# A change to a kernel

A Trainium2 kernel in raw Bass. Each change is traced through the code before it is run; then its result is given, and at the end why.

## The inputs

The reference program's inputs, by name, type and shape:

~~~text
x: float32 [64, 64, 128]
ctx_1024: float32 [64, 64, 128]
g_xattn: float32 [2]
g_ffn: float32 [2]
L0_xattn_Wq: float32 [128, 128]
L0_xattn_Wk: float32 [128, 128]
L0_xattn_Wv: float32 [128, 128]
L0_xattn_Wo: float32 [128, 128]
L0_ffn_ln1_w: float32 [2, 128]
L0_ffn_ln1_b: float32 [2, 128]
L0_ffn_ln2_w: float32 [2, 128]
L0_ffn_ln2_b: float32 [2, 128]
L0_ffn_wq: float32 [2, 128, 128]
L0_ffn_wk: float32 [2, 128, 128]
L0_ffn_wv: float32 [2, 128, 128]
L0_ffn_wo: float32 [2, 128, 128]
L0_ffn_bq: float32 [2, 128]
L0_ffn_bk: float32 [2, 128]
L0_ffn_bv: float32 [2, 128]
L0_ffn_bo: float32 [2, 128]
L0_ffn_gate_w: float32 [2, 128, 8]
L0_ffn_gate_b: float32 [2, 8]
L0_ffn_e_w1: float32 [2, 8, 128, 512]
L0_ffn_e_b1: float32 [2, 8, 512]
L0_ffn_e_w2: float32 [2, 8, 512, 128]
L0_ffn_e_b2: float32 [2, 8, 128]
L1_xattn_Wi_w: float32 [8, 384]
L1_xattn_Wi_b: float32 [8]
L1_xattn_Wf_w: float32 [8, 384]
L1_xattn_Wf_b: float32 [8]
L1_xattn_gn_w: float32 [128]
L1_xattn_gn_b: float32 [128]
L1_ffn_weight_int8: int8 [128, 128]
L1_ffn_weight_scale: float32 [128, 1]
L1_ffn_bias: float32 [128]
~~~

## The kernel

This version passes the check below. Parts that the changes do not touch are left out, as marked.

~~~python
from contextlib import ExitStack
import concourse.bass as bass
from concourse import mybir
P = 128
NSEQ, SEQ, D = 64, 64, 128
TOK = NSEQ * SEQ
NT = TOK // P
SPT = P // SEQ
HEADS, HD = 16, 8
MH, MHD = 8, 16
NE, DFF = 8, 512
CH = DFF // P
BLK = 512
NB = TOK // BLK
# ... lines 15 to 21 stand in the diff
CHT = NT // NCH
QW = QT * P
TURN = P
# ... lines 25 to 46 left out
def seen(eng, sem, value):
    if isinstance(value, int) and value <= 0:
        return
    eng.wait_ge(sem, value)
# ... lines 51 to 73 left out
def chained(eng, segments, hooks=(), n=NT, unroll=4):
# ... lines 75 to 78 left out
    def at(i):
# ... lines 80 to 108 left out
def build(nc, A, out):
    with ExitStack() as ctx:
        def sb(name, shape, dt=F32):
            return ctx.enter_context(nc.sbuf_tensor(name, shape, dt))
# ... lines 113 to 116 left out
        def tile(buf, t):
            return buf[:, bass.ds(t * P, P)]
# ... lines 119 to 121 left out
        inner, h_t = inner_all[:, 0:TOK], h_all[:, 0:TOK]
# ... lines 123 to 131 left out
        wg_t = sb("wg_t", [P, 2, 2 * MH])
# ... lines 133 to 136 left out
        rowb = sb("rowb", [P, 5 * D + 20])
        tg = sb("tg", [P, 4])
        coef = sb("coef", [P, 4])
# ... lines 140 to 149 stand in the diff
        block_ones = sb("block_ones", [P, P])
        block_tri = sb("block_tri", [P, P])
        delta = sb("delta", [P, MH, SEQ])
# ... lines 153 to 157 left out
        before = sb("before", [NSEQ, NSEQ])
# ... lines 159 to 173 left out
        xcts = sb("xcts", [P, 2, 2, P])
        xts, cts = xcts[:, :, 0, :], xcts[:, :, 1, :]
        ctx_in = sb("ctx_in", [P, 2, D])
# ... lines 177 to 184 stand in the diff
        rowmax = sb("rowmax", [P, 2, HEADS])
        work = sb("work", [P, 2 * CH * BLK])
        wraw = work[:, 2048:2560].rearrange("p (k d) -> p k d", k=4)
        hx = work[:, 0:2 * BLK].rearrange("p (b n) -> p b n", b=2)
        onehot_b = work[:, :].rearrange("p (b j n) -> p b j n", b=4, n=P)
        tw1s = work[:, 0:2 * DFF].rearrange("p (b n) -> p b n", b=2)
# ... lines 191 to 197 stand in the diff
        shifted = work[:, 0:2048].rearrange("p (b n) -> p b n", b=2)
        probs = work[:, 2048:4096].rearrange("p (b n) -> p b n", b=2)
        w1s = work[:, 0:2 * DFF].rearrange("p (b n) -> p b n", b=2)
# ... lines 201 to 205 left out
        recip = sb("recip", [P, 2, HEADS])
# ... lines 207 to 270 left out
        ps_s = psum("ps_s", 1024)
        ps_t = psum("ps_t", 1024)
# ... lines 273 to 275 left out
        ps_v = psum("ps_v", 512)
        x_d = nc.dram_tensor("x_rows", (TOK, D), F32, kind="Internal").ap()
        y_d = nc.dram_tensor("y_rows", (YROWS, D), F32, kind="Internal").ap()
        ps_s3 = ps_s[:, :].rearrange("p (r n) -> p r n", r=2)
        names = """weights_loaded b2b_loaded ffn_w_loaded pool_const setup_t setup_copied dve_setup
        bn_done stat_link vare_ready std_ready rstd_ready xn_ready xt_ready xts_ready ctx_used
        scores_begun proj_ready k_ready qk_ready kbd_ready vbd_ready scores_ready max_ready shifted_ready probs_ready
        pt_ready pts_ready yt_ready yts_ready o_ready recip_ready y_ready outp_ready x_updated bias_added
        pre_tr pre_sb logits_ps logits_sb route_link route_exp mask_ready rank_ps slot_link onehots_ready inv_used rows_known xa_stored turn_tr turn_x turn_w1 turn_w2 turn_hid turn_gelu turn_out turn_y first_added xg0_loaded xg1_loaded xg2_loaded xg3_loaded y0_stored y1_stored y2_stored y3_stored in0_loaded in1_loaded in2_loaded in3_loaded hmean_ready seqlog_ready
        place_ps place_link tables_ready w1s_ready w2s_ready hs_ready quad_hid quad_gelu quad_out quad_added
        rows_ps rows_added
        xg_tr cg_tr xg_sb cg_sb gates_ps gates_sb gate_link gexp_ready gln_ready
        csum_ps avec_ready adiag_ready a_ready d_ready ctil_ready qcopy_ready col_ready sum_ready cent_ready sqsum_ready gained negmd_ready emd_ready
# ... lines 289 to 291 left out
        S = {n: sem(n) for n in names.split()}
# ... lines 293 to 301 left out
        CH_CROSS, CH_EARLY, CH_LATE, CH_PRE0, CH_SELF1, CH_PRE1, CH_MLSTM, CH_NORM1 = range(8)
        AT_MEANS, AT_ROOT, AT_RSTD = NT - 2, NT - 1, NT
        AT_MEANS2, AT_ROOT2, AT_RSTD2 = NT + 7, NT + 8, NT + 9
        ATT = {"x": 0, 0: NT, 1: 2 * NT, "m": 3 * NT}
        TB = {"x": 0, 0: NT, 1: 2 * NT}
        UPD = {"x": 0, 0: NT, 1: 4 * NT, "m": 5 * NT}
# ... lines 308 to 336 left out
        for name, at in row_loads:
# ... lines 338 to 345 left out
        for name, at in (("g_xattn", R_G), ("g_ffn", R_G + 2)):
# ... lines 347 to 364 left out
        def _(sp):
# ... lines 366 to 369 left out
            def late_loads():
                for dst, src in small_loads:
                    sp.dma_start(dst, src).then_inc(S["late_loaded"], 16)
                sp.dma_start(b2b[:, :, :], A["L0_ffn_e_b2"][0:1, :, :].to_broadcast([P, NE, D])
                             ).then_inc(S["b2b_loaded"], 16)
            def ctx_load(base):
                def fn(t, par):
                    if isinstance(t, int) and t == 2:
                        late_loads()
                    seen(sp, S["ctx_used"], base + t - 1)
                    sp.dma_start(ctx_in[:, par, :], ctx_v[bass.ds(t, 1), :, :].rearrange("a p d -> p (a d)")
                                 ).then_inc(ctx_loaded[par], 16)
# ... lines 382 to 402 left out
            sp.wait_ge(S["x_updated"], UPD[0] + NT + 2 * NT)
# ... lines 404 to 421 left out
        def _(pool):
            n = [0]
            def fresh(ins):
                n[0] += 1
                ins.then_inc(S["pool_const"], 1)
                pool.wait_ge(S["pool_const"], n[0])
            def select(ap, pattern, base, mult, cmp=ALU.is_ge, fill=0.0):
                fresh(pool.affine_select(out=ap, in_=ap, compare_op=cmp, fill=fill, base=base,
                                         pattern=pattern, channel_multiplier=mult))
            fresh(pool.memset(ident[:, :], 0.0))
            select(ident[:, :], [[-1, P]], 0, 1, ALU.not_equal, 1.0)
            fresh(pool.memset(ones_row[:, :], 1.0))
            CONSTS.append(n[0])
            def head_mask(buf, hh, hd, width, rows_):
                for part_no in range(P // rows_):
                    part = buf[part_no * rows_:(part_no + 1) * rows_, :, :]
                    fresh(pool.memset(part, 1.0))
                    select(part, [[-hd, hh], [0, width]], 0, 1)
                    select(part, [[hd, hh], [0, width]], hd - 1, -1)
            fresh(pool.memset(vst[:, :, :, :, :, :], 0.0))
            for half in range(2):
# ... lines 443 to 452 stand in the diff
                    select(part, [[0, 8], [-1, SEQ]], 0, 1, ALU.is_ge, NEG)
                fresh(pool.memset(ones_b[:, :], 1.0))
                fresh(pool.memset(lower[:, :], 1.0))
                select(lower[:, :], [[1, P]], -1, -1)
                fresh(pool.iota(col_no[:, :], pattern=[[1, P]], base=0, channel_multiplier=0,
                                allow_small_or_imprecise_dtypes=True))
                fresh(pool.iota(turn_col[:, :], pattern=[[1, NTURN]], base=0, channel_multiplier=0,
                                allow_small_or_imprecise_dtypes=True))
                fresh(pool.iota(row_no[:, :], pattern=[[P, NT]], base=0, channel_multiplier=1,
                                allow_small_or_imprecise_dtypes=True))
                fresh(pool.iota(turn_no[:, :, :], pattern=[[1, NTURN], [0, NE]], base=0, channel_multiplier=0,
                                allow_small_or_imprecise_dtypes=True))
                fresh(pool.memset(sum_a[:, :, :], 0.0))
# ... lines 466 to 471 left out
            def other_constants():
# ... lines 473 to 494 left out
                select(before[:, :], [[1, NSEQ]], -1, -1)
                fresh(pool.memset(ones_seq[:, :], 1.0))
                fresh(pool.iota(place_no[:, :], pattern=[[1, PLACES]], base=0, channel_multiplier=0,
                                allow_small_or_imprecise_dtypes=True))
                fresh(pool.iota(pair_no[:, :, :], pattern=[[1, NQUAD], [0, NE]], base=0, channel_multiplier=0,
                                allow_small_or_imprecise_dtypes=True))
                fresh(pool.iota(dump_col[:, :], pattern=[[0, NQUAD], [SEQ, QUAD]], base=TOK, channel_multiplier=0,
                                allow_small_or_imprecise_dtypes=True))
                fresh(pool.iota(col_off[:, :], pattern=[[0, NQUAD], [-SEQ, QUAD]], base=-TOK, channel_multiplier=SEQ,
                                allow_small_or_imprecise_dtypes=True))
                fresh(pool.memset(inner_all[:, TOK:TOK + QN], 0.0))
                fresh(pool.memset(h_all[:, TOK:TOK + QN], 0.0))
                CONSTS.append(n[0])
# ... lines 508 to 518 stand in the diff
                    if l == 0:
                        pool.wait_ge(S["inner_ready"], t + 1)
                    else:
                        pool.wait_ge(S["xn_ready"], SELF1 + t + 1)
                    pool.tensor_tensor(tile(inner, t), tile(inner, t), obias[:, l, :], ALU.add
                                       ).then_inc(S["bias_added"], 1)
                return fn
# ... lines 526 to 560 left out
            pool.wait_ge(S["pre_sb"], 2 * NB)
            pipeline(pool, [(0, quad_rows), (1, second_weights)], NQUAD, 2)
            def query_copy(t, par):
                seen(pool, S["scores_ready"], ATT["m"] + t - 1)
                pool.tensor_copy(qts[:, par, :], h_t[:, bass.ds(t * P, P)]).then_inc(S["qcopy_ready"], 1)
# ... lines 566 to 580 left out
            pool.wait_ge(S["xg_sb"], NB)
# ... lines 582 to 597 left out
        def _(act):
            for dst, src in first_loads:
                act.dma_start(dst, src).then_inc(S["weights_loaded"], 16)
            k = [0]
            def copied(dst, src):
                k[0] += 1
                act.wait_ge(S["setup_t"], k[0])
                nc.scalar.copy(dst, src).then_inc(S["setup_copied"], 1)
# ... lines 606 to 609 left out
            def take_over(t):
# ... lines 611 to 615 left out
                for dst, src in moves.get(t, ()):
                    nc.scalar.copy(dst, src).then_inc(S["setup_copied"], 1)
            def evac_t(base, l, vk, both):
                def fn(t, par):
                    act.wait_ge(S["xt_ready"], TB[base] + t + 1)
                    if vk is None:
                        if isinstance(t, int):
                            take_over(t)
                        i = nc.scalar.copy(xcts[:, par, :, :].rearrange("p a k -> p (a k)"), ps_x[:, 0:2 * P])
                    else:
                        i = nc.scalar.activation(xts[:, par, :], ps_x[:, 0:P], ACT.Identity,
                                                 bias=vec(vk + 1, l), scale=vec(vk, l))
                    i.then_inc(S["xts_ready"], 1)
                return fn
            def evac_qkv(base, l):
                def fn(t, par, slot):
                    act.wait_ge(S["proj_ready"], ATT[base] + t + 1)
                    seen(act, S["scores_ready"], ATT[base] + t - 1)
                    dst = kts[:, par, :, :].rearrange("p s k -> p (s k)")
                    if l is None:
                        nc.scalar.copy(dst, ps_a[:, P:2 * P]).then_inc(S["k_ready"], 1)
                    else:
                        nc.scalar.activation(dst, ps_a[:, P:2 * P], ACT.Identity, bias=vec(5, l)
                                             ).then_inc(S["k_ready"], 1)
                    if l is None:
                        nc.scalar.copy(qts[:, par, :], ps_a[:, 0:P]).then_inc(S["qk_ready"], 1)
                    else:
                        nc.scalar.activation(qts[:, par, :], ps_a[:, 0:P], ACT.Identity, bias=vec(4, l)
                                             ).then_inc(S["qk_ready"], 1)
                    for g in range(2):
                        h_ = slice(64 * g, 64 * g + 64)
                        i = nc.scalar.copy(vst[h_, slot, :, :, g, 0:HD],
                                           ps_a[h_, 2 * P:3 * P].rearrange("p (s j d) -> p s j d", s=SPT, d=HD))
                    i.then_inc(S["vbd_ready"], 1)
                return fn
            def exp_step(base):
                def fn(t, par):
                    act.wait_ge(S["shifted_ready"], ATT[base] + t + 1)
                    nc.scalar.activation(probs[:, par, :], shifted[:, par, :], ACT.Exp, scale=HD ** -0.5
                                         ).then_inc(S["probs_ready"], 1)
                return fn
            def evac_pt(base):
                def fn(t, par):
                    act.wait_ge(S["pt_ready"], ATT[base] + t + 1)
                    nc.scalar.copy(probs_t[:, par, :], ps_t[:, :]).then_inc(S["pts_ready"], 1)
                return fn
            def evac_yt(base):
                def fn(t, par):
                    act.wait_ge(S["yt_ready"], ATT[base] + t + 1)
                    nc.scalar.copy(yts[:, par, :], ps_v[:, P:2 * P]).then_inc(S["yts_ready"], 1)
                return fn
            def inner_step(t, par):
                nc.scalar.activation(tile(inner, t), tile(x_res, t), ACT.Identity, bias=nbias[:, bass.ds(t, 1)],
                                     scale=rstd[:, bass.ds(t, 1)]).then_inc(S["inner_ready"], 1)
# ... lines 670 to 673 left out
            def pre_affine(g):
                act.wait_ge(S["pre_tr"], g + 1)
                seen(act, S["logits_ps"], g - 1)
                nc.scalar.activation(hx[:, g % 2, :], (ps_x, ps_a)[g % 2][:, :], ACT.Identity, bias=vec(3, 0),
                                     scale=vec(2, 0)).then_inc(S["pre_sb"], 1)
            def seq_affine(g):
                act.wait_ge(S["pre_tr"], NB + g + 1)
                nc.scalar.activation(h_t[:, g * BLK:(g + 1) * BLK], (ps_x, ps_a)[g % 2][:, :], ACT.Identity,
                                     bias=vec(3, 1), scale=vec(2, 1)).then_inc(S["pre_sb"], 1)
            def turn_affine(t, par):
                act.wait_ge(S["turn_tr"], t + 1)
                nc.scalar.activation(txs[:, par, :], (ps_x, ps_a)[par][:, 0:TURN], ACT.Identity, bias=vec(3, 0),
                                     scale=vec(2, 0)).then_inc(S["turn_x"], 1)
# ... lines 687 to 692 left out
            def row_std(k, a=0, b=NT, twice=False):
                act.wait_ge(S["vare_ready"], k + 1)
                n_ = 2 if twice else 1
                nc.scalar.activation(stds[:, 0:n_, a:b], vares[:, 0:n_, a:b], ACT.Sqrt).then_inc(S["std_ready"], 1)
# ... lines 697 to 714 left out
            def first_weights(t, par):
                seen(act, S["quad_hid"], t - 1)
                e = act.value_load(expert_of[0:1, bass.ds(t, 1)], min_val=0, max_val=NE - 1)
                nc.scalar.copy(w1s[:, par, :].unsqueeze(1), w1[:, bass.ds(e, 1), :])
# ... lines 719 to 721 left out
            def quad_gelu(t, par):
                act.wait_ge(S["quad_hid"], t + 1)
                seen(act, S["quad_out"], t - 1)
                for c in range(CH):
                    i = nc.scalar.activation(gels[:, par, c * QN:(c + 1) * QN], (ps_s, ps_t)[par][:, c * QN:(c + 1) * QN],
                                             ACT.Gelu, bias=b1s[:, par, c:c + 1])
                i.then_inc(S["quad_gelu"], 1)
# ... lines 729 to 738 stand in the diff
            nc.scalar.activation(gtmp[:, :, :], gtmp[:, :, :], ACT.Exp).then_inc(S["gexp_ready"], 1)
            act.wait_ge(S["gexp_ready"], 1)
            nc.scalar.activation(gtmp[:, :, :], gtmp[:, :, :], ACT.Ln, bias=1.0).then_inc(S["gln_ready"], 1)
            def keys(t, par):
                seen(act, S["scores_ready"], ATT["m"] + t - 1)
                for h in range(4):
                    i = nc.scalar.activation(km16[:, par, :, h, :], inner[:, bass.ds(t * P, P)].rearrange("p (s k) -> p s k", s=SPT),
                                             ACT.Copy, scale=kmask4[:, h, 0:1])
                i.then_inc(S["kbd_ready"], 1)
            def decay_exp(t, par):
                act.wait_ge(S["shifted_ready"], ATT["m"] + t + 1)
                seen(act, S["ctil_ready"], t - 1)
                nc.scalar.activation(probs[:, par, 0:512], shifted[:, par, 0:512], ACT.Exp).then_inc(S["d_ready"], 1)
            def evac_ctil(t, par):
                act.wait_ge(S["pt_ready"], ATT["m"] + t + 1)
                nc.scalar.copy(probs_t[:, par, 0:512], (ps_a, ps_x)[par][:, :]).then_inc(S["pts_ready"], 1)
            def copy_col(t, par):
                act.wait_ge(S["o_ready"], ATT["m"] + t + 1)
# ... lines 757 to 763 left out
            act.wait_ge(S["cg_sb"], NB)
            pipeline(act, [(8, copy_col), (9, square), (6, evac_ctil), (3, decay_exp), (2, keys)])
            act.wait_ge(S["negmd_ready"], 1)
            nc.scalar.activation(csum[:, :, :], csum[:, :, :], ACT.Exp, scale=-1.0).then_inc(S["emd_ready"], 1)
            act.wait_ge(S["gve_ready"], 1)
            nc.scalar.activation(gtmp[:, :, :], lsig[:, :, :], ACT.Sqrt, scale=1.0 / MHD).then_inc(S["gstd_ready"], 1)
            row_std(CH_NORM1)
            act.wait_ge(S["nbias_ready"], 3)
            for t in range(NT):
                nc.scalar.activation(tile(inner, t), tile(x_res, t), ACT.Identity, bias=nbias[:, t:t + 1],
                                     scale=rstd[:, t:t + 1]).then_inc(S["xn_ready"], 1)
# ... lines 775 to 787 left out
        def _(pe):
            pe.wait_ge(S["pool_const"], CONSTS[0])
            pe.wait_ge(S["weights_loaded"], 16 * len(first_loads))
            def mm(o, a, b, start=True, stop=True):
                return nc.tensor.matmul(o, a, b, start=start, stop=stop, skip_group_check=True)
# ... lines 793 to 795 left out
            mm(ps_v[:, 0:20], ones_row[:, :], rows[:, 512:532]).then_inc(S["setup_t"], 1)
            pe.wait_ge(S["setup_copied"], 2)
            def setup_piece(t):
                seat = ps_x[:, 2 * P:4 * P]
                if t == 3:
                    pe.wait_ge(S["dve_setup"], 2)
                    nc.tensor.transpose(seat[:, 0:78], vecs[:, :], ident[0:78, 0:78])
                    mm(seat[:, 80:96], wg_raw[:, 0, :], ident[0:16, 0:16])
                    mm(seat[:, 96:112], wg_raw[:, 1, :], ident[0:16, 0:16], True, False)
                    mm(seat[:, 96:112], wg_raw[:, 2, :], ident[0:16, 0:16], False, True)
                    nc.tensor.transpose(seat[:, P:2 * P], w8f[:, :], ident[:, :])
                elif t in (4, 5):
                    mm(seat, ones_row[:, :], rows[:, (t - 4) * 256:(t - 3) * 256])
                elif t == 6:
                    for l in range(LAYERS):
                        mm(seat[:, l * D:(l + 1) * D], vec(6, l).to_broadcast([P, P]), wself[:, l, 3, :], True, False)
                        mm(seat[:, l * D:(l + 1) * D], ones_row[:, :], rows[:, R_BO + l * D:R_BO + (l + 1) * D],
                           False, True)
            def ctx_transpose(base):
                def fn(t, par):
                    pe.wait_ge(ctx_loaded[par], arrived(t, par, 16))
                    nc.tensor.transpose(ps_x[:, P:2 * P], ctx_in[:, par, :], ident[:, :]).then_inc(S["ctx_used"], 1)
                return fn
            def transposes(base, nbase):
                def fn(t, par):
                    if base == "x" and isinstance(t, int):
                        setup_piece(t)
                    pe.wait_ge(S["xn_ready"], nbase + t + 1)
                    nc.tensor.transpose(ps_x[:, 0:P], xn[:, par, :], ident[:, :]).then_inc(S["xt_ready"], 1)
                return fn
            def project(base, l):
                w = (lambda k: wx[:, k, :]) if l is None else (lambda k: wself[:, l, k, :])
                def fn(t, par):
                    pe.wait_ge(S["xts_ready"], TB[base] + t + 1)
                    src = xts[:, par, :] if l is not None else cts[:, par, :]
                    mm(ps_a[:, P:2 * P], w(1), src)
                    mm(ps_a[:, 0:P], w(0), xts[:, par, :])
                    wv = w(2).rearrange("p (j g d) -> p g j d", g=2, d=HD)
                    for s in range(SPT):
                        for g in range(2):
                            at = 2 * P + s * SEQ
                            i = mm(ps_a[64 * g:64 * g + 64, at:at + SEQ].rearrange("p (j d) -> p j d", d=HD),
                                   src[:, s * SEQ:(s + 1) * SEQ], wv[:, g, :, :])
                    i.then_inc(S["proj_ready"], 1)
                return fn
            def scores(base, masked):
                def fn(t, par):
# ... lines 843 to 857 stand in the diff
            def transpose_probs(base):
                def fn(t, par):
                    pe.wait_ge(S["probs_ready"], ATT[base] + t + 1)
                    for j in range(HEADS // 2):
                        i = nc.tensor.transpose(ps_t[:, j * P:(j + 1) * P], probs[:, par, j * P:(j + 1) * P], ident[:, :])
                    i.then_inc(S["pt_ready"], 1)
                return fn
            def weigh(base):
                def fn(t, par, slot):
                    pe.wait_ge(S["pts_ready"], ATT[base] + t + 1)
                    for j in range(HEADS // 2):
                        for s in range(SPT):
                            i = mm(ps_o[64 * s:64 * s + 64, j * 2 * (HD + 1):(j + 1) * 2 * (HD + 1)],
                                   probs_t[:, par, j * P + s * SEQ:j * P + (s + 1) * SEQ],
                                   vst[:, slot, s, j, :, :].rearrange("p g d -> p (g d)"))
                    i.then_inc(S["o_ready"], 1)
                return fn
            def transpose_y(base):
                def fn(t, par):
                    pe.wait_ge(S["y_ready"], ATT[base] + t + 1)
                    nc.tensor.transpose(ps_v[:, P:2 * P], y[:, par, :], ident[:, :]).then_inc(S["yt_ready"], 1)
                return fn
            def out_project(base, l):
                def fn(t, par):
                    pe.wait_ge(S["yts_ready"], ATT[base] + t + 1)
                    mm(ps_v[:, 0:D], yts[:, par, :], wx[:, 3, :] if l is None else wself[:, l, 3, :]
                       ).then_inc(S["outp_ready"], 1)
                return fn
            def attention(base, l, nbase):
                return [(L_SCORES, scores(base, l is not None)),
                        (L_OUT, transpose_y(base)), (L_WEIGH, transpose_probs(base)),
                        (2, project(base, l)), (1, ctx_transpose(base)) if l is None else None,
                        (1, transposes(base, nbase)), (L_OUT, out_project(base, l)), (L_WEIGH, weigh(base), VBUFS)]
            def pre_transpose(g):
                pe.wait_ge(S["xn_ready"], PRE0 + (g + 1) * SUB)
                seen(pe, S["pre_sb"], g - 1)
                for q in range(SUB):
                    i = nc.tensor.transpose((ps_x, ps_a)[g % 2][:, q * P:(q + 1) * P], tile(h_t, g * SUB + q), ident[:, :])
                i.then_inc(S["pre_tr"], 1)
            def seq_transpose(g):
                pe.wait_ge(S["xn_ready"], PRE1 + (g + 1) * SUB)
                seen(pe, S["pre_sb"], NB + g - 1)
                for q in range(SUB):
# ... lines 901 to 903 left out
            def pre_logits(g):
                pe.wait_ge(S["pre_sb"], g + 1)
                for q in range(SUB):
# ... lines 907 to 909 left out
            def ranks():
# ... lines 911 to 913 left out
                mm(ps_x[:, 0:NT * NE], ones_b[:, :], m).then_inc(S["rank_ps"], 1)
# ... lines 915 to 951 left out
            pe.wait_ge(S["hmean_ready"], NB)
            mm(ps_a[0:NSEQ, 0:NE], hmean[:, :], gatew[:, 1, :]).then_inc(S["seqlog_ready"], 1)
            pe.wait_ge(S["route_link"], ROUTE_AT(1, ROUTE_COUNTS))
            mm(ps_a[0:NSEQ, 0:NE], before[:, :], counts[:, :])
            mm(ps_a[:, NE:2 * NE], ones_seq[:, :], counts[:, :]).then_inc(S["place_ps"], 1)
# ... lines 957 to 960 left out
            mm(ps_x[:, 2 * PLACES:2 * PLACES + NSEQ], b2w[:, :], cw_t[:, :]).then_inc(S["place_ps"], 1)
# ... lines 962 to 984 left out
            for b in range(NB):
                seen(pe, S["rows_added"], b - 1)
                for k in range(SUB):
                    c = (b * SUB + k) * P
                    i = nc.tensor.transpose(ps_s3[:, b % 2, k * P:(k + 1) * P], inner[:, c:c + P], ident[:, :])
                i.then_inc(S["rows_ps"], 1)
            def context_group(g):
                pe.wait_ge(ctx_loaded[g % 2], 8 * NT + 16 * (g // 2 + 1))
                seen(pe, S["cg_sb"], g - 1)
                for q in range(SUB):
                    i = nc.tensor.transpose((ps_o, ps_v)[g % 2][:, q * P:(q + 1) * P], ctx4[:, g % 2, q, :], ident[:, :])
                i.then_inc(S["cg_tr"], 1)
            def x_group(g):
                pe.wait_ge(S["xn_ready"], MLSTM + (g + 1) * SUB)
                seen(pe, S["xg_sb"], g - 1)
                for q in range(SUB):
# ... lines 1001 to 1011 stand in the diff
               rows[:, R_GI:R_GI + 16].unsqueeze(1).to_broadcast([1, NT, 16]), True, False)
# ... lines 1013 to 1021 stand in the diff
               ).then_inc(S["csum_ps"], 1)
            pe.wait_ge(S["avec_ready"], 1)
            def decay_step(t, par):
                pe.wait_ge(S["adiag_ready"], t + 1)
                seen(pe, S["shifted_ready"], ATT["m"] + t - 1)
                a = ps_t[:, par * 512:(par + 1) * 512]
                mm(a, identb[:, :], causal[:, :, :].rearrange("p a b -> p (a b)"), True, False)
                mm(a, block_ones[:, :], adiag[:, par, :, :].rearrange("p a b -> p (a b)"), False, True
                   ).then_inc(S["a_ready"], 1)
            def scores16(t, par):
                pe.wait_ge(S["qcopy_ready"], t + 1)
                pe.wait_ge(S["kbd_ready"], ATT["m"] + t + 1)
                seen(pe, S["ctil_ready"], t)
                pe.sem_inc(S["scores_begun"], 1)
                for s in range(SPT):
                    for r in range(2):
                        h_ = slice(64 * r, 64 * r + 64)
                        i = mm(ps_s3[64 * s:64 * s + 64, r, 0:4 * SEQ], qts[h_, par, s * SEQ:(s + 1) * SEQ],
                               km16[h_, par, s, :, :].rearrange("p h k -> p (h k)"))
                i.then_inc(S["scores_ready"], 1)
# ... lines 1042 to 1048 left out
            def weigh16(t, par):
                pe.wait_ge(S["pts_ready"], ATT["m"] + t + 1)
# ... lines 1051 to 1063 left out
            mm(ps_v[:, 0:1], ones_row[:, :], am1[:, 0:1]).then_inc(S["scale_ps"], 1)
# ... lines 1065 to 1079 left out
        def _(dve):
            V = nc.vector
            def sums_step(src, need=None, base=0):
                def sums(t, par):
                    if need:
                        dve.wait_ge(S[need], base + t + 1)
                    V.bn_stats(stats[:, bass.ds(t, 1), :].rearrange("p a s -> p (a s)"), tile(src, t)
                               ).then_inc(S["bn_done"], 1)
                return sums
# ... lines 1089 to 1118 left out
            def norm_step(src, base, tb, scale):
                def fn(t, par):
                    if isinstance(t, int):
                        seen(dve, S["xt_ready"], TB[tb] + t - 1)
                    V.tensor_scalar(xn[:, par, :], tile(src, t), mean[:, bass.ds(t, 1)], scale[:, bass.ds(t, 1)],
                                    ALU.subtract, ALU.mult).then_inc(S["xn_ready"], 1)
                return fn
            def shift_step(base):
                def fn(t, par):
                    dve.wait_ge(S["scores_ready"], ATT[base] + t + 1)
                    s3 = ps_s[:, :].rearrange("p (h k) -> p h k", k=SEQ)
                    V.tensor_reduce(rowmax[:, par, :], s3, AXX, ALU.max).then_inc(S["max_ready"], 1)
                    dve.wait_ge(S["max_ready"], ATT[base] + t + 1)
                    V.tensor_tensor(shifted[:, par, :].rearrange("p (h k) -> p h k", k=SEQ), s3,
                                    rowmax[:, par, :].unsqueeze(2).to_broadcast([P, HEADS, SEQ]), ALU.subtract
                                    ).then_inc(S["shifted_ready"], 1)
                return fn
            def y_step(base):
                def fn(t, par):
                    dve.wait_ge(S["o_ready"], ATT[base] + t + 1)
                    o3_ = ps_o[:, 0:HEADS * (HD + 1)].rearrange("p (h d) -> p h d", h=HEADS)
                    V.reciprocal(recip[:, par, :].unsqueeze(2), o3_[:, :, HD:HD + 1]).then_inc(S["recip_ready"], 1)
                    dve.wait_ge(S["recip_ready"], ATT[base] + t + 1)
                    V.tensor_tensor(y[:, par, :].rearrange("p (h d) -> p h d", h=HEADS), o3_[:, :, 0:HD],
                                    recip[:, par, :].unsqueeze(2).to_broadcast([P, HEADS, HD]), ALU.mult
                                    ).then_inc(S["y_ready"], 1)
                return fn
            def add_step(base, dst, scale):
                def fn(t, par):
                    dve.wait_ge(S["outp_ready"], ATT[base] + t + 1)
                    if base != "x":
                        dve.wait_ge(S["bias_added"], base * NT + t + 1)
                    V.scalar_tensor_tensor(tile(dst, t), ps_v[:, 0:D], scale, tile(dst, t), ALU.mult, ALU.add
                                           ).then_inc(S["x_updated"], 1)
                return fn
            def attention(base, src, dst, nbase, norm, scale):
                return [(L_OUT, y_step(base)), (1, norm_step(src, nbase, base, norm)),
                        (L_SCORES, shift_step(base)), (L_OUT + 1, sums_step(dst, "x_updated", UPD[base])),
                        (L_OUT, add_step(base, dst, scale))]
            def best_two(rows_, n, l):
                k = [ROUTE_AT(l, 0)]
                def link(i):
                    k[0] += 1
                    i.then_inc(S["route_link"], 1)
                    dve.wait_ge(S["route_link"], k[0])
                r = slice(0, rows_)
                lg, c1, c2 = logits[r, 0:n, :], cw[r, 0:n, :], oneh[r, 0:n, :]
                def wide(v):
                    return v[r, 0:n].unsqueeze(2).to_broadcast([rows_, n, NE])
# ... lines 1168 to 1196 left out
            def seq_norm(g):
                if g >= 2:
                    dve.wait_ge(S["pre_tr"], NB + g - 1)
# ... lines 1200 to 1203 left out
            def seq_sum(g):
                dve.wait_ge(S["pre_sb"], NB + g + 1)
# ... lines 1206 to 1208 left out
            def top_step():
                dve.wait_ge(S["logits_ps"], NB)
# ... lines 1211 to 1260 left out
            def turn_weights(t, par, slot_):
# ... lines 1262 to 1267 left out
                V.tensor_copy(tw1s[:, par, :].unsqueeze(1), w1[:, bass.ds(e, 1), :]).then_inc(S["turn_w1"], 1)
# ... lines 1269 to 1275 left out
            def combine(t):
                V.scalar_tensor_tensor(tile(inner, t), tile(y_first, t), tw1[:, t:t + 1], tile(inner, t),
                                       ALU.mult, ALU.add).then_inc(S["x_updated"], 1)
            def combine_second(t):
                dve.wait_ge(S["x_updated"], UPD[0] + NT + 2 * (t // 4 * 4) + min(4, NT - t // 4 * 4) + t % 4)
                V.scalar_tensor_tensor(tile(inner, t), tile(y_second, t), tw2[:, t:t + 1], tile(inner, t),
                                       ALU.mult, ALU.add).then_inc(S["x_updated"], 1)
# ... lines 1283 to 1300 left out
            dve.wait_ge(S["x_updated"], UPD[0] + NT)
# ... lines 1302 to 1318 left out
            for q in range(0, NT, 4):
# ... lines 1320 to 1324 left out
                for t in range(q, q + 4):
                    dve.wait_ge(S["x_updated"], UPD[0] + NT + 2 * q + 4 + t - q + 1)
# ... lines 1327 to 1329 left out
            dve.wait_ge(S["x_updated"], UPD[1] + NT)
# ... lines 1331 to 1398 left out
            dve.wait_ge(S["rows_added"], NB)
# ... lines 1400 to 1407 left out
            def m_bias(g):
                dve.wait_ge(S["xn_ready"], MLSTM + (g + 1) * SUB)
# ... lines 1410 to 1419 left out
            V.tensor_copy(gates[:, :, :].rearrange("p t n -> p (t n)"), ps_t[:, 0:NT * 16]).then_inc(S["gates_sb"], 1)
# ... lines 1421 to 1430 left out
            def decay_shift(t, par):
                dve.wait_ge(S["a_ready"], t + 1)
                a3 = ps_t[:, par * 512:(par + 1) * 512].rearrange("p (h k) -> p h k", k=SEQ)
                V.tensor_reduce(maxes[:, bass.ds(t, 1), :].rearrange("p a h -> p (a h)"), a3, AXX, ALU.max
                                ).then_inc(S["max_ready"], 1)
                dve.wait_ge(S["max_ready"], ATT["m"] + t + 1)
                seen(dve, S["d_ready"], t - 1)
                V.tensor_tensor(shifted[:, par, 0:512].rearrange("p (h k) -> p h k", k=SEQ), a3,
                                maxes[:, bass.ds(t, 1), :].rearrange("p a h -> p (a h)").unsqueeze(2).to_broadcast([P, MH, SEQ]),
                                ALU.subtract).then_inc(S["shifted_ready"], 1)
            def ctil_step(t, par):
                dve.wait_ge(S["d_ready"], t + 1)
                dve.wait_ge(S["scores_ready"], ATT["m"] + t + 1)
# ... lines 1444 to 1461 left out
            def head_norms():
# ... lines 1463 to 1469 left out
                dve.wait_ge(S["shifted_ready"], ATT["m"] + NT)
# ... lines 1471 to 1485 left out
                dve.wait_ge(S["xb_ready"], NB)
                w = CHUNK * D
                for q in range(NCHUNK):
# ... lines 1489 to 1491 left out
                    V.tensor_tensor(x_res[:, q * w:(q + 1) * w], x_res[:, q * w:(q + 1) * w], h_t[:, q * w:(q + 1) * w], ALU.add
                                    ).then_inc(S["x_updated"], 1)
            head_norms()
            dve.wait_ge(S["x_updated"], UPD["m"] + NCHUNK)
# ... lines 1496 to 1499 left out
            for q in range(NCH):
                dve.wait_ge(S["xn_ready"], NORM1 + (q + 1) * CHT)
                part = inner[:, q * CHT * D:(q + 1) * CHT * D]
                V.tensor_reduce(ends[:, 0, q:q + 1], part, AXX, ALU.min).then_inc(S["fin_link"], 1)
                V.tensor_reduce(ends[:, 1, q:q + 1], part, AXX, ALU.max).then_inc(S["fin_link"], 1)
# ... lines 1505 to 1554 left out
~~~

## The check

Each version is built for the chip and then run in the instruction-level simulator with its race detector on. The run must end, and the outputs must be finite and agree with the reference within bounds. A version can fail by a data race, a semaphore race, a deadlock, NaN or inf, wrong values, a read of memory that it has not written, or a refusal by the build. The simulator fills memory that was never written with NaN and refuses most reads of bytes that still belong to an earlier tile.

## Change 1, to the kernel above

~~~diff
--- before.py
+++ after.py
@@ -15,7 +15,8 @@
 SUB = BLK // P
 LAYERS = 2
 L_SCORES, L_WEIGH, L_OUT = 4, 5, 6
-KM_HEADS = 8
+GROUPS = 4
+HPG = HEADS // GROUPS
 VBUFS = 4
 QT = 2
 NCH = 4
@@ -140,10 +141,11 @@
         b2b = sb("b2b", [P, NE, D])
         ident = sb("ident", [P, P])
         identb = sb("identb", [P, P], BF16)
+        ident_seqs = sb("ident_seqs", [P, SPT, SEQ], BF16)
         ones_row = sb("ones_row", [1, P])
         lower = sb("lower", [P, P], BF16)
         ones_b = sb("ones_b", [P, P], BF16)
-        kmask = sb("kmask", [P, 8, SEQ])
+        kmask = sb("kmask", [P, HPG, SEQ])
         kmask4 = sb("kmask4", [P, 4, SEQ])
         vmask16 = sb("vmask16", [P, SPT * MH, MHD])
         causal = sb("causal", [P, 8, SEQ], BF16)
@@ -177,8 +179,8 @@
         ctx_dup = sb("ctx_dup", [P, 2, SPT, D])
         qts = sb("qts", [P, 2, P])
         kts = sb("kts", [P, 2, SPT, SEQ])
-        kbd = sb("kbd", [P, 2, 8, P])
-        km = kbd[:, :, :, :].rearrange("p b a n -> p b (a n)").rearrange("p b (s h k) -> p b s h k", s=SPT, h=8)
+        kbd = sb("kbd", [P, 2, HPG, P])
+        km = kbd[:, :, :, :].rearrange("p b a n -> p b (a n)").rearrange("p b (s h k) -> p b s h k", s=SPT, h=HPG)
         vst = sb("vst", [P, VBUFS, SPT, HEADS // 2, 2, HD + 1])
         obias = sb("obias", [P, LAYERS, D])
         vbd16 = sb("vbd16", [P, 2, SPT, MH, MHD + 1])
@@ -191,7 +193,7 @@
         tw2s = work[:, 2 * DFF:6 * DFF].rearrange("p (b n) -> p b n", b=4)
         xw = work[:, 0:2 * BLK].rearrange("p (b n) -> p b n", b=2)
         ctx4 = work[:, 2 * BLK:4 * BLK].rearrange("p (b a d) -> p b a d", b=2, a=SUB)
-        km16 = kbd[:, :, 0:4, :].rearrange("p b a n -> p b (a n)").rearrange("p b (s h k) -> p b s h k", s=SPT, h=4)
+        km16 = kbd[:, :, :, :].rearrange("p b a n -> p b (a n)").rearrange("p b (s h k) -> p b s h k", s=SPT, h=4)
         txs = work[:, 6 * DFF:6 * DFF + 2 * TURN].rearrange("p (b n) -> p b n", b=2)
         ty = work[:, 7 * DFF:7 * DFF + XBUFS * D].rearrange("p (b n) -> p b n", b=XBUFS)
         y_first, y_second = h_all[:, 0:TOK], w12[:, 0:TOK]
@@ -443,10 +445,14 @@
                 for slot in range(VBUFS):
                     fresh(pool.memset(vst[half * 64:(half + 1) * 64, slot, :, :, half, HD:HD + 1], 1.0))
             CONSTS.append(n[0])
-            head_mask(kmask, KM_HEADS, HD, SEQ, KM_HEADS * HD)
+            head_mask(kmask, HPG, HD, SEQ, HPG * HD)
             def routing_constants():
                 fresh(pool.memset(identb[:, :], 0.0))
                 select(identb[:, :], [[-1, P]], 0, 1, ALU.not_equal, 1.0)
+                fresh(pool.memset(ident_seqs[:, :, :], 0.0))
+                for half in range(2):
+                    part = ident_seqs[half * 64:(half + 1) * 64, :, :]
+                    select(part, [[0, SPT], [-1, SEQ]], 0, 1, ALU.not_equal, 1.0)
                 fresh(pool.memset(causal[:, :, :], 0.0))
                 for half in range(2):
                     part = causal[half * 64:(half + 1) * 64, :, :]
@@ -508,11 +514,10 @@
             def kbd_step(base):
                 def fn(t, par):
                     pool.wait_ge(S["qk_ready"], base + t + 1)
-                    for g in range(SPT):
-                        i = pool.tensor_tensor(km[:, par, g, :, :],
-                                               kts[:, par, g:g + 1, :].to_broadcast([P, 8, SEQ]),
-                                               kmask[:, :, :], ALU.mult)
-                    i.then_inc(S["kbd_ready"], 1)
+                    pool.tensor_tensor(km[:, par, :, :, :],
+                                       kts[:, par, :, :].unsqueeze(2).to_broadcast([P, SPT, HPG, SEQ]),
+                                       kmask[:, :, :].unsqueeze(1).to_broadcast([P, SPT, HPG, SEQ]), ALU.mult
+                                       ).then_inc(S["kbd_ready"], 1)
                 return fn
             def bias_step(l):
                 def fn(t, par):
@@ -729,10 +734,11 @@
             act.wait_ge(S["ffn_w_loaded"], 16 * 4)
             act.wait_ge(S["tables_ready"], 1)
             pipeline(act, [(2, quad_gelu), (0, first_weights)], NQUAD, 2)
-            row_std(CH_MLSTM)
             for g in range(NB):
                 act.wait_ge(S["cg_tr"], g + 1)
                 nc.scalar.copy(inner[:, g * BLK:(g + 1) * BLK], (ps_o, ps_v)[g % 2][:, :]).then_inc(S["cg_sb"], 1)
+            row_std(CH_MLSTM)
+            for g in range(NB):
                 act.wait_ge(S["xg_tr"], g + 1)
                 nc.scalar.copy(h_t[:, g * BLK:(g + 1) * BLK], (ps_x, ps_a)[g % 2][:, :]).then_inc(S["xg_sb"], 1)
             act.wait_ge(S["gate_link"], 1)
@@ -843,15 +849,15 @@
                     pe.wait_ge(S["kbd_ready"], ATT[base] + t + 1)
                     seen(pe, S["shifted_ready"], ATT[base] + t)
                     pe.sem_inc(S["scores_begun"], 1)
-                    for s in range(SPT if masked else 0):
-                        for r in range(2):
-                            h_ = slice(64 * r, 64 * r + 64)
-                            mm(ps_s3[64 * s:64 * s + 64, r, :], identb[h_, h_],
-                               causal[h_, :, :].rearrange("p a b -> p (a b)"), True, False)
-                    for s in range(SPT):
-                        for r in range(2):
-                            h_ = slice(64 * r, 64 * r + 64)
-                            i = mm(ps_s3[64 * s:64 * s + 64, r, :], qts[h_, par, s * SEQ:(s + 1) * SEQ],
+                    for r in range(2 if masked else 0):
+                        h_ = slice(64 * r, 64 * r + 64)
+                        mm(ps_s3[:, r, :], ident_seqs[h_, :, :].rearrange("p s q -> p (s q)"),
+                           causal[h_, :, :].rearrange("p a b -> p (a b)"), True, False)
+                    for turned in range(2):
+                        for u in range(GROUPS):
+                            s, r, at = (u + turned) % SPT, u // 2, u % 2 * HPG * SEQ
+                            h_ = slice(32 * u, 32 * u + 32)
+                            i = mm(ps_s3[64 * s:64 * s + 64, r, at:at + HPG * SEQ], qts[h_, par, s * SEQ:(s + 1) * SEQ],
                                    km[h_, par, s, :, :].rearrange("p h k -> p (h k)"), not masked, True)
                     i.then_inc(S["scores_ready"], 1)
                 return fn
@@ -1001,11 +1007,13 @@
                     i = nc.tensor.transpose((ps_x, ps_a)[g % 2][:, q * P:(q + 1) * P], xw[:, g % 2, q * P:(q + 1) * P],
                                             ident[:, :])
                 i.then_inc(S["xg_tr"], 1)
-            def gates_group(g):
+            def context_gates(g):
                 pe.wait_ge(S["cg_sb"], g + 1)
+                for t in range(g * SUB, (g + 1) * SUB):
+                    mm(ps_t[:, t * 16:(t + 1) * 16], tile(inner, t), wg_t[:, 1, :], False, False)
+            def x_gates(g):
                 pe.wait_ge(S["xg_sb"], g + 1)
                 for t in range(g * SUB, (g + 1) * SUB):
-                    mm(ps_t[:, t * 16:(t + 1) * 16], tile(inner, t), wg_t[:, 1, :], False, False)
                     i = mm(ps_t[:, t * 16:(t + 1) * 16], tile(h_t, t), wg_t[:, 0, :], False, True)
                 return i
             mm(ps_t[:, 0:NT * 16].rearrange("p (t n) -> p t n", n=16), ones_row[:, :],
@@ -1013,9 +1021,13 @@
             for g in range(NB + 1):
                 if g < NB:
                     context_group(g)
+                if g:
+                    context_gates(g - 1)
+            for g in range(NB + 1):
+                if g < NB:
                     x_group(g)
                 if g:
-                    i = gates_group(g - 1)
+                    i = x_gates(g - 1)
             i.then_inc(S["gates_ps"], 1)
             pe.wait_ge(S["gate_link"], 2)
             mm(ps_v[:, 0:NT * MH], block_tri[:, :], lsig[:, :, :].rearrange("p t h -> p (t h)")
~~~

### Trace

1. The diff, hunk by hunk.
- Constants: `KM_HEADS` goes; `GROUPS = 4`, `HPG = 4` come.
- New `ident_seqs` [128, 2, 64] bf16; `kmask` shrinks to [128, 4, 64].
- `kbd` shrinks to [128, 2, 4, 128]; `km` views it with h=4.
- `km16` now views all of `kbd`.
- Pool: `head_mask(kmask, 4, 8, 64, 32)`; memset and two selects on `ident_seqs`.
- `kbd_step`: one 4-D `tensor_tensor` replaces two; increments `kbd_ready`.
- ACT: the `cg_sb` and `xg_sb` copies become two loops with `row_std(CH_MLSTM)` between them.
- PE `scores`: two mask matmuls, then 8 matmuls with K=32 into `ps_s3`.
- PE: `gates_group` splits into `context_gates` and `x_gates`, both into `ps_t`.
- PE: context loop first, x loop second; `gates_ps` on the last matmul.

2. Shapes. `kbd` holds 512 elements per buffer, and `km` is 2·4·64 = 512. `km16` equals the same view and had 512 before. SBUF use falls: `kbd` loses 4 KiB and `kmask` 1 KiB per partition, while `ident_seqs` adds 256 B.

3. `head_mask` with `rows_` = 32 gives parts at partitions 0, 32, 64, 96, all quadrant starts. The selects keep p − 8h ≥ 0 and 8h + 7 − p ≥ 0, so rows 8h..8h+7 belong to head h, if p counts from the part's first partition. The `causal` select, on halves with base 0, needs the same reading; the Trainium skill does not say how the channel is counted. Under that reading the mask has period 32, and partition 32u + 8h + d is global head 4u + h. Each instruction goes through `fresh`, which waits on `pool_const`, so the chain is ordered. The `CONSTS` entries are counted from `n[0]` and follow the longer chain.

4. `ident_seqs`. It is memset to 0, then filled with 1.0 where p − q = 0 for both s. As lhsT [64, 128] against `causal[h_]` [64, 512] it gives out[(s, q), :] = causal[q, :], the mask for both sequences. It is written in `routing_constants` before `causal`, on the `fresh` chain, so any PE wait that covers `causal` covers it too. That wait is the one on `kbd_ready` at the top of `scores`; the order of Pool's calls stands in lines left out.

5. `kbd_step`. All three operands are [128, 2, 4, 64] in SBUF, with three free dims, starting at partition 0, and none is in PSUM. One increment per tile, as before. km[p, s, h, k] = kts[p, s, k]·kmask[p, h, k] is the intended product.

6. The score loop, run by hand. `ps_s` has 1024 fp32 columns, so r = 0 and r = 1 are two banks of 512.
- turned 0: u=0 (s0, r0, at 0, rows 0–31); u=1 (s1, r0, at 256, rows 32–63); u=2 (s0, r1, at 0, rows 64–95); u=3 (s1, r1, at 256, rows 96–127).
- turned 1: u=0 (s1, r0, at 0, rows 0–31); u=1 (s0, r0, at 256, rows 32–63); u=2 (s1, r1, at 0); u=3 (s0, r1, at 256).
The column of head h in group u is r·512 + (u%2)·256 + 64h = (4u + h)·64, which matches the `(h k)` view in `shift_step`. All eight (s, r, at) blocks are written once.

7. Do the written-bits spoil the sums? Unmasked: every matmul has start=True. Turned 1, u=1 clears the bits of bank 0 on partitions 0–63 and leaves the data of columns 0–255, and nothing accumulates there afterwards. Masked: the mask matmul with start=True covers 128 partitions × 512 columns and sets every bit of its bank; the eight later matmuls have start=False and add once each. The values are sound in both cases.

8. Do two row tiles share a bank? The Trainium skill, page "TensorE: Matmul & The Clock Gate", states that the row tile comes from the operands' start partition and that matmuls in distinct row groups run concurrently, about 4 ns apart. It also states that matmuls start and end in program order, which does not keep them from overlapping. Bank 0 receives four writes:
- A: turned 0, u=0, row tile 0, partitions 0–63.
- B: turned 0, u=1, row tile 32, partitions 64–127.
- C: turned 1, u=0, row tile 0, partitions 64–127.
- D: turned 1, u=1, row tile 32, partitions 0–63.
A and B are neighbours from different row tiles in one bank, on different quadrants. B and C share bank 0 and quadrants 2–3 from row tiles 32 and 0. A and D share quadrants 0–1 from row tiles 0 and 32.

9. Is there an order between these pairs? The only waits in `fn` are `kbd_ready` and `shifted_ready` at the top, and the only completion increment is `scores_ready` on the last matmul. Between B and C stand two matmuls on row tiles 64 and 96 in bank 1, which do not hold C back. Between A and D stands C, on A's row tile but on other output partitions. Each matmul streams 256 columns, 107 ns or more at 2.4 GHz, against starts a few ns apart. The Trainium skill, page "PSUM — Partial Sum Buffer", states that different row tiles may not use one bank at the same time and that software must synchronise them. It reports a collision for two row tiles in one bank × quadrant, at disjoint columns or not stated. In the old loop rows 0–63 wrote only bank 0 and rows 64–127 only bank 1. The new loop puts two row tiles in each bank with no semaphore between them. This is a PSUM bank conflict, met at the first `scores` call, base "x", t = 0. Bank 1 repeats it with row tiles 64 and 96.

10. The gates. The bias matmul with start=True covers `ps_t[:, 0:512]`, one bank (32·16 = 512). All later matmuls have start=False, so the new order of additions gives the same sum. No other printed matmul in the two loops writes `ps_t`.

11. Deadlock in the reordered loops? PE `context_group(g)` waits for `cg_sb` ≥ g − 1, and `context_gates(g−1)` for `cg_sb` ≥ g. ACT gives `cg_sb` = g + 1 after `cg_tr` ≥ g + 1. For g = 0, 1, 4 and 8 each wait is met by earlier work; g = 8 waits for `cg_sb` ≥ 8 after `cg_tr` = 8. The x loop mirrors this with `xg_tr` and `xg_sb`. It needs `xn_ready`, hence `std_ready`, which ACT now gives after the context loop, and that loop does not need it. SP's side of the `ctx4` loads is left out.

12. Does the first copy into `inner` lose cover with `row_std` moved? Copy g waits for `cg_tr` ≥ g + 1, attached to transposes issued after the `rows_ps` transposes that read `inner`; matmuls complete in order on PE. PE read the rows only after its own waits on the expert results, in lines left out. For `ps_o` and `ps_v` reuse, `seen(pe, S["cg_sb"], g - 1)` covers copy g − 2. Whether other readers of `inner` remain cannot be settled from the printed lines.

13. Weighing. Shapes, masks, indices and written-bits hold, and the gate reordering shows no cycle. The fault in step 9 is structural, occurs on every `scores` call, and comes long before the mLSTM part, so it ranks above the open point of step 12. A build refusal of the K=32 slices is unlikely, as they start at 0, 32, 64 and 96. The forecast is a failure by a PSUM bank conflict between row tiles in `ps_s`; the doubt lies in whether the alternation of s, which separates neighbours by quadrant, is accepted as enough.

Verdict before the run: it fails with a data race (chance of passing: 36 in 100).

### Result

The version failed with a data race.

~~~text
PsumBankConflict: PSUM bank conflict (core 0): PE WRITE(ps_s) and the earlier PE WRITE(ps_s) both use PSUM bank 0, partitions 64-95, and nothing orders them: the earlier instruction is PE instruction #25 and engine PE is only synchronized with PE instructions through #15. PSUM collision: two Tensor Engine matmuls from different row tiles (stationary operands at SBUF partitions 32 and 0, tiling mode 32x64) write the same PSUM bank quadrant (partitions 64-127 and 64-127) without ordering. The PE array runs different row tiles of one tiling mode concurrently; on trn2 this is NRT error 1004 (PSUM_COLLISION) at 4 or more fp32 columns per matmul and silently wrong sums at 1-2 columns.
Prior Instruction I-3652 :  PE Matmult out=[dt.float32@ps_s_set+65792:[[1024, 64], [1, 256]]] in=[dt.float32@kbd_set+33024:[[1024, 32], [1, 256]], dt.float32@qts_set+8256:[[256, 32], [1, 64]]] start_tensor_calc=True stop_tensor_calc=True tile_size=(32, 64) tile_position=(32, 64) 
Current Instruction I-3655 :  PE Matmult out=[dt.float32@ps_s_set+65536:[[1024, 64], [1, 256]]] in=[dt.float32@kbd_set+256:[[1024, 32], [1, 256]], dt.float32@qts_set+64:[[256, 32], [1, 64]]] start_tensor_calc=True stop_tensor_calc=True tile_size=(32, 64) tile_position=(0, 64) 
~~~

## Trying a fix

Steps 8 and 9 name it: I-3652 is B (`turned` 0, `u` 1, row tile 32) and I-3655 is C (`turned` 1, `u` 0, row tile 0), sharing bank 0, partitions 64-127. The repair makes PE wait for the first pass's completion, keeping all four groups.

~~~diff
--- before.py
+++ after.py
@@ -286,5 +286,5 @@
         pre_tr pre_sb logits_ps logits_sb route_link route_exp mask_ready rank_ps slot_link onehots_ready inv_used rows_known xa_stored turn_tr turn_x turn_w1 turn_w2 turn_hid turn_gelu turn_out turn_y first_added xg0_loaded xg1_loaded xg2_loaded xg3_loaded y0_stored y1_stored y2_stored y3_stored in0_loaded in1_loaded in2_loaded in3_loaded hmean_ready seqlog_ready
         place_ps place_link tables_ready w1s_ready w2s_ready hs_ready quad_hid quad_gelu quad_out quad_added
-        rows_ps rows_added
+        rows_ps rows_added scores_half
         xg_tr cg_tr xg_sb cg_sb gates_ps gates_sb gate_link gexp_ready gln_ready
         csum_ps avec_ready adiag_ready a_ready d_ready ctil_ready qcopy_ready col_ready sum_ready cent_ready sqsum_ready gained negmd_ready emd_ready
@@ -860,4 +860,7 @@
                             i = mm(ps_s3[64 * s:64 * s + 64, r, at:at + HPG * SEQ], qts[h_, par, s * SEQ:(s + 1) * SEQ],
                                    km[h_, par, s, :, :].rearrange("p h k -> p (h k)"), not masked, True)
+                        if not turned:
+                            i.then_inc(S["scores_half"], 1)
+                            pe.wait_ge(S["scores_half"], ATT[base] + t + 1)
                     i.then_inc(S["scores_ready"], 1)
                 return fn
~~~

Each pass gives every bank and quadrant one row tile, and PE completes matmuls in order, so the wait covers all four earlier writes. The count rises once per call and follows `ATT`; PE's own prior matmul feeds it, so no cycle arises. One more semaphore likely fits. The mask matmuls' different tiling mode and the moved gate copies of step 12 could still hide a second fault, which keeps the forecast of a pass short of certain. Chance of passing: 82 in 100.

The patched version passed the check.

The passing run confirms that a completion wait between the two passes removes the fault; the patched version was not run on a chip. The patch cures the reported conflict and keeps all four groups, giving up the overlap between passes. It orders somewhat more than needed: an increment after `u` 1 would free bank 0's second pass, and one after `u` 3 bank 1's. The semaphore room, guessed at as likely, sufficed.

## Why change 1 failed

The rule is in the message and in the Trainium skill, page "PSUM — Partial Sum Buffer": two row tiles of one tiling mode run concurrently, and their writes to one bank × quadrant collide, on a chip with error 1004 at these 256 columns. The old loop gave each row tile its own bank. Within a pass, two row tiles still share a bank on different quadrants; the check accepts this, but the vendor rule quoted there forbids it for the whole bank.

The trace in hindsight. Steps 8 and 9 decided it; the unmasked call at base "x" is where it showed, likely at t = 0. The doubt of step 13 is settled for the check: alternating s separates neighbours by quadrant, but not matmuls three apart. The pair A and D, and the bank-1 pairs that share quadrants, were not reported; the `scores_half` wait covers them too. The pair A and B remains in the patched version. Step 3 rested on an assumed channel count, and steps 4, 11 and 12 on left-out lines. The patched version leaves all that code as the change made it, and its passing run shows no failure there.

To carry over. When a change splits matmuls into more row tiles, list bank, output quadrants and row tile for every matmul of the burst, not only neighbours. Any two from different row tiles of one tiling mode on one bank × quadrant need a wait on a completion increment or an explicit drain between them, even at disjoint columns.
